# A change to a kernel

A Trainium2 kernel in raw Bass. Each change is traced through the code before it is run; then its result is given, and at the end why.

## The inputs

The reference program's inputs, by name, type and shape:

~~~text
x: float32 [64, 32, 512]
itok_B_3_7: int32 [64]
itok_B_2_6: int32 [64]
L0_cond_weight: float32 [8, 512, 512]
L0_ffn_gate: float32 [8, 16]
L0_ffn_kernel: float32 [512, 512]
L0_ffn_bias: float32 [512]
L0_ffn_lora_A: float32 [16, 32, 512]
L0_ffn_lora_B: float32 [16, 512, 32]
L0_ffn_lora_A_shared: float32 [32, 512]
L0_ffn_lora_B_shared: float32 [512, 32]
L1_cond_W_gate: float32 [1376, 512]
L1_cond_W_up: float32 [1376, 512]
L1_cond_W_down: float32 [512, 1376]
L1_cond_A_gate: float32 [1, 16, 16, 512]
L1_cond_B_gate: float32 [1, 16, 1376, 16]
L1_cond_A_up: float32 [1, 16, 16, 512]
L1_cond_B_up: float32 [1, 16, 1376, 16]
L1_cond_A_down: float32 [1, 16, 16, 1376]
L1_cond_B_down: float32 [1, 16, 512, 16]
L1_ffn_W: float32 [512, 512]
L1_ffn_b: float32 [512]
L1_ffn_A: float32 [64, 512]
L1_ffn_B: float32 [512, 64]
L1_ffn_gate_w: float32 [4, 512]
L1_ffn_gate_b: float32 [4]
~~~

## The kernel

This version passes the check below. Parts that the changes do not touch are left out, as marked.

~~~python
from contextlib import ExitStack
import numpy as np
import concourse.bass as bass
from concourse import mybir
F32 = mybir.dt.float32
F32R = mybir.dt.float32r
I32 = mybir.dt.int32
U32 = mybir.dt.uint32
ACT = mybir.ActivationFunctionType
ALU = mybir.AluOpType
AX = mybir.AxisListType
P = 128
ITEMS, ITEM_T, D = 64, 32, 512
TOKENS = ITEMS * ITEM_T
C = D // P
N_COND = 8
GROUPS, N_LORA, RANK0 = 8, 16, 32
BI = 4
BT = BI * ITEM_T
NBLK = (ITEMS + N_COND * (BI - 1)) // BI
SLOTS = NBLK * BI
F = 1376
NF = -(-F // P)
N_ADP, RANK1 = 16, 16
GI = P // RANK1
GT = GI * ITEM_T
RANKS = (8, 16, 32, 64)
RMAX = RANKS[-1]
NR = len(RANKS)
RS = RMAX + NR
LINKS = 9 + NR
SORTED = 23
TB = 512
NTB = TOKENS // TB
NGT = TB // GT
SUB = TB // P
UNROLL = 4
RING = 4
AHEAD = RING
GPB = TB * GROUPS // TOKENS
R2 = GPB * RANK0
STAB = 3 * P
FIX = 3 * D
CONST_W = {
# ... lines 45 to 48 left out
CONST_AT = {}
# ... lines 50 to 53 left out
CONST_N = _at
CONST_EARLY = CONST_AT["item_mask"]
def constants():
    c = np.zeros((P, CONST_N), np.float32)
    def put(name, a):
        a = np.asarray(a, np.float32)
        a = a.reshape(a.shape[0], -1)
        c[:a.shape[0], CONST_AT[name]:CONST_AT[name] + a.shape[1]] = a
# ... lines 62 to 67 left out
    put("before", np.arange(ITEMS)[:, None] < np.arange(ITEMS)[None])
    put("item_no", np.broadcast_to(np.arange(ITEMS)[:, None], (ITEMS, P)))
    put("adapter_no", np.broadcast_to(np.arange(N_COND), (P, N_COND)))
    put("adapter_eighth", np.broadcast_to(np.arange(N_COND) / N_COND, (P, N_COND)))
    put("fours", np.broadcast_to(BI * np.arange(ITEMS // BI), (P, ITEMS // BI)))
    e = np.arange(N_COND)
    put("earlier", np.broadcast_to((e[None] < e[:, None]).reshape(1, -1), (P, N_COND ** 2)))
    put("slot_no", np.broadcast_to(np.arange(SLOTS), (P, SLOTS)))
    put("dummy", np.broadcast_to(ITEMS + np.arange(SLOTS), (P, SLOTS)))
    put("quadrant", p // ITEM_T == np.arange(BI)[None])
    put("row_in_item", p % ITEM_T)
    put("chunk_row", np.broadcast_to(np.append(np.arange(NF) * N_ADP * RANK1, 0), (P, NF + 1)))
    put("rank_row", p % RANK1)
    return c
def two_layers(nc, a, out):
    with ExitStack() as ctx:
        base = -(-nc.sbuf_base // 64) * 64
        top = {"at": base}
        def sb(name, shape, dt, at=None):
            size = 4 * int(np.prod(shape[1:]))
            if at is None:
                at = top["at"]
                top["at"] = at + -(-size // 32) * 32
            return nc.alloc_sbuf_tensor_at(name, list(shape), dt, offset=at)
        def pair(name, shape):
            return sb(name + "_hi", shape, F32R), sb(name + "_lo", shape, F32R)
        def psum(name, shape):
            return ctx.enter_context(nc.psum_tensor(name, list(shape), F32))
        def sem(name):
            return ctx.enter_context(nc.semaphore(name))
# ... lines 98 to 184 left out
        tok_at = top["at"]
        tok = sb("tok", [P, SUB, D], F32)
        tokf = sb("x_t", [P, C, TB], F32, at=tok_at)
        ht_hi, ht_lo = pair("ht", [P, C, TB])
# ... lines 189 to 194 left out
        r64_lo = sb("r64_lo", [RMAX, TB], F32R)
        fix = sb("fix", [P, NGT, FIX], F32)
        at_hi, at_lo = pair("at", [P, 2, D])
        tm_at = top["at"]
# ... lines 199 to 203 left out
        be = sb("be", [2 * R2, D], F32R, at=be_at)
        bd_hi, bd_lo = pair("bd", [P, NGT, D])
        gu_raw = sb("gu_raw", [P, 2 * D], F32)
        gu_at = top["at"]
        gu_hi, gu_lo = pair("gu", [P, 2, 2 * D])
        dn_raw = sb("dn_raw", [P, D], F32)
        dn_hi, dn_lo = pair("dn", [P, 2, D])
        ab = sb("ab", [P, 2, NGT, STAB], F32)
        bu_hi, bu_lo = pair("bu", [P, 2, NGT, 2 * P])
        ad_hi, ad_lo = pair("ad", [P, 2, NGT * P])
        scores_at = top["at"]
# ... lines 215 to 219 left out
        r64 = sb("r64", [2 * R2, TB], F32, at=r64_at)
        soft = sb("soft", [P, 12, SUB, NR], F32)
        mexp = sb("mexp", [P, SUB, RMAX], F32, at=tm_at)
        main_top = top["at"]
        assert main_top <= nc.sbuf_usable_end
# ... lines 225 to 234 left out
        A_BANK = (psT, psG, psT, psX)
        def cst(name, rows=P):
            return const[0:rows, CONST_AT[name]:CONST_AT[name] + CONST_W[name]]
        h0_dram = nc.dram_tensor("h0_scratch", [TOKENS + SLOTS * ITEM_T, D], F32, kind="Internal").ap()
        names = """ids0_in const_in shared_in gate_in small_in lora_a_in lora_b_in kraw_in late_in
# ... lines 240 to 243 left out
            w_hi_s w_lo_s xs_in0 xs_in1 xs_in2 xs_in3 xs_ps xs_hi xs_lo c_ps c_out c_st0 c_st1 c_st2 c_st3
            wf_hi_s wf_lo_s rb_lo_s
            h0_in h0t_ps h0t_hi h0t_lo ae_s be_s ae_l be_l x_in t0_ps t0_m t0_hi t0_lo x1_ps x1_f x1_hi_s x1_lo_s
            idx_b fix_in at_ps at_hi_s at_lo_s tg_ps tg_m tg_hi_s tg_lo_s bd_hi_s bd_lo_s
            idx_r gu_in dn_in ab_in0 ab_in1 gu_hi_s gu_lo_s bu_hi_s bu_lo_s dn_hi_s dn_lo_s
            ad_ps ad_hi_s ad_lo_s gate_ps up_ps silu_s act_f_s act_hi_s act_lo_s td_ps dn_ps
            td_m td_hi_s td_lo_s h_ps h_hi_s h_lo_s r_ps r_sb sc_ps sc_v exp_s soft_v mexp_s mask_ps
            xa_m xa_hi xa_lo lin_ps x1_sum_s out_ps out_v out_st""".split()
        S = {n: sem(n) for n in names}
        block = ctx.enter_context(nc.Block())
        def value(eng, count):
            return count if isinstance(count, int) else eng.to_reg(count)
        def alone(eng):
            eng.wait_ge(S["const_in"], 16)
        def last(fc, before=0):
            return isinstance(fc, int) and fc == NF - 1 - before
        def chunks(eng, body, head, tail):
            rounds = (NF - head - tail) // UNROLL
            for fc in range(head):
                body(fc, fc // 2, fc % 2)
            with eng.Fori(0, rounds) as i:
                for k in range(head, head + UNROLL):
                    body(UNROLL * i + k, UNROLL // 2 * i + k // 2, k % 2)
            for fc in range(head + UNROLL * rounds, NF):
                body(fc, fc // 2, fc % 2)
        def multiplied(eng):
            eng.wait_ge(S["c_ps"], NBLK)
        def scattered(eng):
            for ring in range(RING):
                eng.wait_ge(S[f"c_st{ring}"], 16 * len(range(ring, NBLK, RING)))
        def token_blocks(eng, body):
            with eng.Fori(0, NTB - 1) as t:
                body(t, True)
            body(NTB - 1, False)
        def ae_of(t):
            return a_eff[:, :, bass.ds(t * R2, R2)].unsqueeze(2).broadcast_to([P, C, 2, R2])
        def doubled(ae):
            return ae[:].rearrange("p c (k n) -> p c k n", k=2)
        @block.sync
        def _(sp):
# ... lines 284 to 289 left out
            def load_w(k):
                e = sp.value_load(w_order[0:1, k:k + 1], min_val=0, max_val=N_COND - 1)
                sp.dma_start(w_raw[:, k, :], a["cond_w"][bass.ds(e, 1), :, :].rearrange("e p n -> (e p) n")
                             ).then_inc(S[f"w_in{k}"], 16)
# ... lines 294 to 308 left out
            scattered(sp)
            h0_rows = h0_dram[0:TOKENS, :].rearrange("(t s p) d -> t p s d", s=SUB, p=P)
            def load_h0(t):
                sp.wait_ge(S["x1_hi_s"], C * t)
                sp.wait_ge(S["x1_lo_s"], C * t)
                sp.dma_start(tok[:], h0_rows[bass.ds(t, 1)].rearrange("t p s d -> (t p) s d")
                             ).then_inc(S["h0_in"], 16)
            def load_x(t):
                sp.wait_ge(S["h0t_ps"], C * t + C)
                sp.dma_start(tokf[:], a["x_t"][bass.ds(t, 1), :, :].rearrange("t p (c n) -> (t p) c n", c=C)
                             ).then_inc(S["x_in"], 16)
            load_h0(0)
            load_x(0)
            def body(t, more):
                def load_gu(fc, n):
                    sp.wait_ge(S["gu_hi_s"], n)
                    sp.wait_ge(S["gu_lo_s"], n)
                    sp.dma_start(gu_raw[:], a["gu"][bass.ds(fc, 1), :, :].rearrange("f p n -> (f p) n")
                                 ).then_inc(S["gu_in"], 16)
                def load(fc, j, par):
                    n = NF * t + fc
                    if not last(fc):
                        load_gu(fc + 1, n + 1)
                    sp.wait_ge(S["dn_hi_s"], n)
                    sp.wait_ge(S["dn_lo_s"], n)
                    sp.dma_start(dn_raw[:], a["dn"][bass.ds(fc, 1), :, :].rearrange("f p n -> (f p) n")
                                 ).then_inc(S["dn_in"], 16)
                load_gu(0, NF * t)
                chunks(sp, load, 2, 1)
                if more:
                    load_h0(t + 1)
                    load_x(t + 1)
                for o in range(C):
                    count = value(sp, C * t + o + 1)
                    alone(sp)
                    sp.wait_ge(S["out_v"], count)
                    sp.dma_start(out[bass.ds(t, 1), :, o * TB:o * TB + TB].rearrange("t p n -> (t p) n"), ob[:, o, :]
                                 ).then_inc(S["out_st"], 16)
# ... lines 347 to 349 left out
        def _(pool):
            def low(dst, x, hi, s):
                pool.tensor_tensor(dst, x, hi, ALU.subtract).then_inc(s, 1)
            def gather(b):
                ring = b % RING
                pool.indirect_dma_start(xs[:, ring, :], None, a["x"], bass.IndirectOffsetOnAxis(idx_g[:, b:b + 1], 0)
                                        ).then_inc(S[f"xs_in{ring}"], 16)
            def scatter(b):
                ring = b % RING
                pool.indirect_dma_start(h0_dram, bass.IndirectOffsetOnAxis(idx_s[:, b:b + 1], 0), h0[:, ring, :], None
                                        ).then_inc(S[f"c_st{ring}"], 16)
            pool.wait_ge(S["idx_ready"], 1)
            for b in range(RING):
                gather(b)
            for b in range(RING, RING + AHEAD):
                pool.wait_ge(S["xs_ps"], b - RING + 1)
                gather(b)
            for b in range(NBLK):
                pool.wait_ge(S["c_out"], b + 1)
                scatter(b)
                if b + RING + AHEAD < NBLK:
                    pool.wait_ge(S["xs_ps"], b + AHEAD + 1)
                    gather(b + RING + AHEAD)
            pool.wait_ge(S["ae_s"], 1)
            low(doubled(ae_lo), ae_of(0), doubled(ae_hi), S["ae_l"])
            multiplied(pool)
            pool.wait_ge(S["idx_tab_ready"], 1)
            def rows(fc, par, n):
                pool.tensor_copy(idx_row[:, par, :].unsqueeze(2), idx_blk[:, :, bass.ds(fc, 1)]
                                 ).then_inc(S["idx_r"], 1)
                count = value(pool, n + 1)
                alone(pool)
                pool.wait_ge(S["idx_r"], count)
                for g in range(NGT):
                    pool.indirect_dma_start(ab[:, par, g, :], None, a["ab"],
                                            bass.IndirectOffsetOnAxis(idx_row[:, par, g:g + 1], 0)
                                            ).then_inc(S[f"ab_in{par}"], 16)
            def open_block(t):
                even, odd, fixed = (value(pool, 16 * NGT * k * t) for k in (NF // 2 + 1, NF // 2, 1))
                alone(pool)
                pool.wait_ge(S["ab_in0"], even)
                pool.wait_ge(S["ab_in1"], odd)
                pool.wait_ge(S["fix_in"], fixed)
                pool.tensor_copy(idx_blk[:], idx_tab[:, bass.ds(t * NGT, NGT), :]).then_inc(S["idx_b"], 1)
                copied, turned, split = value(pool, t + 1), value(pool, 4 * t), value(pool, t)
                alone(pool)
                pool.wait_ge(S["idx_b"], copied)
                pool.wait_ge(S["at_ps"], turned)
                pool.wait_ge(S["bd_hi_s"], split)
                pool.wait_ge(S["bd_lo_s"], split)
                for g in range(NGT):
                    pool.indirect_dma_start(fix[:, g, :], None, a["fix"],
                                            bass.IndirectOffsetOnAxis(idx_blk[:, g, NF:NF + 1], 0)
                                            ).then_inc(S["fix_in"], 16)
                if isinstance(t, int):
                    scattered(pool)
                    pool.wait_ge(S["beff_ps"], NTB // 2)
                used = value(pool, NF * t)
                alone(pool)
                pool.wait_ge(S["bu_hi_s"], used)
                pool.wait_ge(S["bu_lo_s"], used)
                pool.wait_ge(S["ad_ps"], used)
                rows(0, 0, NF * t)
                rows(1, 1, NF * t + 1)
                if not isinstance(t, int):
                    pool.wait_ge(S["ae_s"], t + 1)
                    low(doubled(ae_lo), ae_of(t), doubled(ae_hi), S["ae_l"])
            open_block(0)
            pool.wait_ge(S["lb_lo_s"], 1)
            pool.wait_ge(S["wf_hi_s"], 1)
            low(wf_lo[:], wf_raw[:], wf_hi[:], S["wf_lo_s"])
            pool.wait_ge(S["wf_hi_s"], 2)
            low(ra_lo[:], ra_raw[:], ra_hi[:], S["wf_lo_s"])
            pool.wait_ge(S["wf_lo_s"], 1)
            def body(t, more):
                def low_gu(par, n):
                    pool.wait_ge(S["gu_hi_s"], n + 1)
                    low(gu_lo[:, par, :], gu_raw[:], gu_hi[:, par, :], S["gu_lo_s"])
                    pool.wait_ge(S["bu_hi_s"], n + 1)
                    low(bu_lo[:, par], ab[:, par, :, P:STAB], bu_hi[:, par], S["bu_lo_s"])
                low_gu(0, NF * t)
                pool.wait_ge(S["bd_hi_s"], t + 1)
                low(bd_lo[:], fix[:, :, 2 * D:FIX], bd_hi[:], S["bd_lo_s"])
                def step(fc, j, par):
                    n = NF * t + fc
                    if not last(fc):
                        low_gu(1 - par, n + 1)
                    pool.wait_ge(S["dn_hi_s"], n + 1)
                    low(dn_lo[:, par, :], dn_raw[:], dn_hi[:, par, :], S["dn_lo_s"])
                    if not last(fc) and not last(fc, 1):
                        used = value(pool, n + 1)
                        alone(pool)
                        pool.wait_ge(S["bu_hi_s"], used)
                        pool.wait_ge(S["bu_lo_s"], used)
                        pool.wait_ge(S["ad_ps"], used)
                        rows(fc + 2, par, n + 2)
                chunks(pool, step, 1, 2)
                if more:
                    open_block(t + 1)
            token_blocks(pool, body)
        @block.scalar
        def _(act):
            def high(dst, x, s):
                act.activation(dst, x, ACT.Copy).then_inc(s, 1)
            act.wait_ge(S["shared_in"], 16)
            high(sh_hi[:], sh[:], S["sh_hi_s"])
            for c in range(C):
                act.wait_ge(S["kern_ps"], c + 1)
                act.activation(kfold[:, c, :], psD[:, c, :], ACT.Copy).then_inc(S["kfold_s"], 1)
            def high_w(e):
                act.wait_ge(S[f"w_in{e}"], 16)
                high(w_hi[:, e, :], w_raw[:, e, :], S["w_hi_s"])
            def high_xs(b):
                act.wait_ge(S["xs_ps"], b + 1)
                if b >= AHEAD:
                    act.wait_ge(S["c_ps"], b - AHEAD + 1)
                high(xs_hi[:, b % AHEAD, :], (psG, psU)[b % 2][:], S["xs_hi"])
            high_w(0)
            high_xs(0)
            high_xs(1)
            high_w(1)
            high_xs(2)
            high_xs(3)
            high_w(2)
            high_w(3)
            for b in range(NBLK):
                if b + AHEAD < NBLK:
                    high_xs(b + AHEAD)
                if b + AHEAD < N_COND:
                    high_w(b + AHEAD)
                if b == 12:
                    act.wait_ge(S["kern_f"], 1)
                    act.wait_ge(S["lora_a_in"], 16)
                    high(la_hi[:], lora_a[:], S["la_hi_s"])
            act.wait_ge(S["gsel_f"], 1)
            high(g_hi[:], gsel[:], S["g_hi_s"])
            multiplied(act)
            act.wait_ge(S["lora_b_in"], 16)
            high(lb_hi[:], lora_b[:], S["lb_hi_s"])
            for j in range(2):
                act.wait_ge(S["aeff_ps"], j + 1)
                act.activation(a_eff[:, 2 * j:2 * j + 2, :],
                               (psG if j == 0 else psU)[:].rearrange("p (c n) -> p c n", c=2), ACT.Copy
                               ).then_inc(S["aeff_done"], 1)
            act.wait_ge(S["aeff_done"], 2)
            high(doubled(ae_hi), ae_of(0), S["ae_s"])
            high(k_hi[:], kraw[:], S["kern_hi"])
            act.wait_ge(S["late_in"], 64)
            high(wf_hi[:], wf_raw[:], S["wf_hi_s"])
            high(ra_hi[:], ra_raw[:], S["wf_hi_s"])
            high(rb[:], rb_raw[:], S["wf_hi_s"])
            for j in range(NTB // 2):
                act.wait_ge(S["beff_ps"], j + 1)
                act.activation(b_eff[:, 2 * j, :], psD[0:R2, j, :], ACT.Copy).then_inc(S["beff_even"], 1)
            act.wait_ge(S["beff_even"], 1)
            high(be[0:R2], b_eff[:, 0, :], S["be_s"])
            def high_h0(t):
                act.wait_ge(S["lin_ps"], t)
                for c in range(C):
                    act.wait_ge(S["h0t_ps"], C * t + c + 1)
                    high(ht_hi[:, c, :], H0_BANK[c][:], S["h0t_hi"])
            high_h0(0)
            def body(t, more):
                act.wait_ge(S["t0_m"], t + 1)
                high(r64_hi[:], r64[:], S["t0_hi"])
                def high_gu(par, n, free, gathers):
                    act.wait_ge(S["gu_in"], 16 * (n + 1))
                    act.wait_ge(S["up_ps"], free)
                    high(gu_hi[:, par, :], gu_raw[:], S["gu_hi_s"])
                    act.wait_ge(S[f"ab_in{par}"], 16 * NGT * gathers)
                    high(bu_hi[:, par], ab[:, par, :, P:STAB], S["bu_hi_s"])
                high_gu(0, NF * t, NF * t, (NF // 2 + 1) * t + 1)
                act.wait_ge(S["fix_in"], 16 * NGT * (t + 1))
                act.wait_ge(S["h_ps"], C * t)
                high(bd_hi[:], fix[:, :, 2 * D:FIX], S["bd_hi_s"])
                for o in range(C):
                    act.wait_ge(S["x1_f"], C * t + o + 1)
# ... lines 527 to 537 left out
                high(at_hi[:, 1, :], A_BANK[3][:], S["at_hi_s"])
                def step(fc, j, par):
                    n = NF * t + fc
                    first = isinstance(fc, int) and fc == 0
                    if not last(fc):
                        high_gu(1 - par, n + 1, n, (NF // 2 + par) * t + j + par + 1)
                    if first:
                        act.wait_ge(S["tg_m"], 2 * t + 2)
                        high(tg_hi[:, 1, :], tm[:], S["tg_hi_s"])
                    act.wait_ge(S["ad_ps"], n + 1)
                    act.wait_ge(S["dn_ps"], n if first else n - 1)
                    high(ad_hi[:, par, :], psX[:, 0:NGT * P], S["ad_hi_s"])
                    act.wait_ge(S["dn_in"], 16 * (n + 1))
                    high(dn_hi[:, par, :], dn_raw[:], S["dn_hi_s"])
                    act.wait_ge(S["gate_ps"], n + 1)
                    act.wait_ge(S["act_f_s"], n)
                    act.activation(silu[:], psG[:], ACT.Silu).then_inc(S["silu_s"], 1)
                    act.wait_ge(S["act_f_s"], n + 1)
                    high(act_hi[:, par, :], act_f[:], S["act_hi_s"])
                chunks(act, step, 1, 1)
                act.wait_ge(S["td_m"], t + 1)
                high(td_hi[:], tm[:], S["td_hi_s"])
# ... lines 560 to 570 left out
                act.wait_ge(S["sc_v"], t + 1)
                act.activation(soft[:, 2], soft[:, 1], ACT.Exp).then_inc(S["exp_s"], 1)
                act.wait_ge(S["xa_m"], t + 1)
                high(r64_hi[0:RMAX], r64[0:RMAX], S["xa_hi"])
# ... lines 575 to 579 left out
        def _(dve):
            def low(dst, x, hi, s):
                dve.tensor_tensor(dst, x, hi, ALU.subtract).then_inc(s, 1)
            done = [0]
            def then(ins):
                done[0] += 1
                ins.then_inc(S["sort_v"], 1)
                dve.wait_ge(S["sort_v"], done[0])
            dve.wait_ge(S["ids0_in"], 16)
            then(dve.tensor_copy(ids0f[:], ids0[:]))
            dve.wait_ge(S["sh_hi_s"], 1)
            low(sh_lo[:], sh[:], sh_hi[:], S["sh_lo_s"])
            dve.wait_ge(S["const_in"], 16)
            dve.tensor_scalar(onehot[:], cst("adapter_no", ITEMS), ids0f[:], None, ALU.is_equal
                              ).then_inc(S["ids_f"], 1)
            dve.wait_ge(S["sort_ps1"], 1)
            then(dve.tensor_tensor(over[:], psX[0:ITEMS, N_COND:2 * N_COND].unsqueeze(2)
                                   .broadcast_to([ITEMS, N_COND, ITEMS // BI]),
                                   cst("fours", ITEMS).unsqueeze(1).broadcast_to([ITEMS, N_COND, ITEMS // BI]),
                                   ALU.is_gt))
            then(dve.tensor_reduce(nblk[:], over[:], AX.X, ALU.add))
            then(dve.tensor_tensor(earlier[:], nblk[:].unsqueeze(1).broadcast_to([ITEMS, N_COND, N_COND]),
                                   cst("earlier", ITEMS).rearrange("p (a b) -> p a b", a=N_COND), ALU.mult))
            then(dve.tensor_reduce(start[:], earlier[:], AX.X, ALU.add))
# ... lines 604 to 610 left out
            square = [ITEMS, N_COND, N_COND]
            then(dve.tensor_tensor(ahead[:], key[:].unsqueeze(1).broadcast_to(square),
                                   key[:].unsqueeze(2).broadcast_to(square), ALU.is_lt))
            then(dve.tensor_reduce(w_slot[:], ahead[:], AX.X, ALU.add))
            square[0] = 1
            then(dve.tensor_tensor(at_slot[:], w_slot[0:1].unsqueeze(1).broadcast_to(square),
                                   cst("adapter_no", 1).unsqueeze(2).broadcast_to(square), ALU.is_equal))
            then(dve.tensor_tensor(order_n[:], at_slot[:], cst("adapter_no", 1).unsqueeze(1).broadcast_to(square),
                                   ALU.mult))
            then(dve.tensor_reduce(order_f[:], order_n[:], AX.X, ALU.add))
# ... lines 621 to 625 left out
            then(dve.tensor_tensor(item_s[:], item_g[:], dummy[:], ALU.add))
            quad = cst("quadrant").unsqueeze(1).broadcast_to([P, NBLK, BI])
            dve.tensor_tensor(sel_g[:], item_g[:].rearrange("p (b j) -> p b j", j=BI), quad, ALU.mult)
            then(dve.tensor_tensor(sel_s[:], item_s[:].rearrange("p (b j) -> p b j", j=BI), quad, ALU.mult))
# ... lines 630 to 638 left out
            def low_w(e):
                dve.wait_ge(S["w_hi_s"], e + 1)
                low(w_lo[:, e, :], w_raw[:, e, :], w_hi[:, e, :], S["w_lo_s"])
            def low_xs(b):
                dve.wait_ge(S["xs_hi"], b + 1)
                low(xs_lo[:, b % AHEAD, :], (psG, psU)[b % 2][:], xs_hi[:, b % AHEAD, :], S["xs_lo"])
            def evacuate(b):
                dve.wait_ge(S["c_ps"], b + 1)
                if b >= RING:
                    dve.wait_ge(S[f"c_st{b % RING}"], 16 * (b // RING))
                dve.tensor_copy(h0[:, b % RING, :], psD[:, b % 4, :]).then_inc(S["c_out"], 1)
            low_w(0)
            low_xs(0)
            low_xs(1)
            low_w(1)
            low_xs(2)
            low_xs(3)
            low_w(2)
            low_w(3)
            for b in range(NBLK):
                evacuate(b)
                if b + AHEAD < NBLK:
                    low_xs(b + AHEAD)
                if b + AHEAD < N_COND:
                    low_w(b + AHEAD)
                if b == 9:
                    dve.wait_ge(S["kraw_in"], 16)
                    dve.wait_ge(S["kfold_s"], C)
                    dve.tensor_tensor(kraw[:], kfold[:], kraw[:], ALU.add).then_inc(S["kern_f"], 1)
                if b == 14:
                    dve.wait_ge(S["la_hi_s"], 1)
                    low(la_lo[:], lora_a[:], la_hi[:], S["la_lo_s"])
                if b == NBLK - AHEAD:
                    dve.wait_ge(S["gate_in"], 16)
                    dve.wait_ge(S["xs_ps"], NBLK)
                    dve.tensor_tensor(gsel[:].rearrange("p k (g r) -> p (k g) r", r=RANK0),
                                      cst("delta").unsqueeze(1).broadcast_to([P, 4 * GROUPS, RANK0]),
                                      gate_v[:].rearrange("p k g -> p (k g)").unsqueeze(2)
                                      .broadcast_to([P, 4 * GROUPS, RANK0]), ALU.mult).then_inc(S["gsel_f"], 1)
                if b == NBLK - AHEAD + 1:
                    dve.wait_ge(S["g_hi_s"], 1)
                    low(g_lo[:], gsel[:], g_hi[:], S["g_lo_s"])
                if b == 11:
                    dve.wait_ge(S["small_in"], 48)
                    dve.tensor_copy(ids1f[:], ids1[:]).then_inc(S["idx_v"], 1)
                    dve.wait_ge(S["idx_v"], 1)
                    dve.tensor_scalar(idx_base[:], ids1f[:], float(RANK1), cst("rank_row"), ALU.mult, ALU.add
                                      ).then_inc(S["idx_v"], 1)
                    dve.wait_ge(S["idx_v"], 2)
                    dve.tensor_tensor(idx_tab[:], idx_base[:].unsqueeze(2).broadcast_to([P, GROUPS, NF + 1]),
                                      cst("chunk_row").unsqueeze(1).broadcast_to([P, GROUPS, NF + 1]), ALU.add
                                      ).then_inc(S["idx_tab_ready"], 1)
            dve.wait_ge(S["lb_hi_s"], 1)
            low(lb_lo[:], lora_b[:], lb_hi[:], S["lb_lo_s"])
            dve.wait_ge(S["kern_hi"], 1)
            low(k_lo[:], kraw[:], k_hi[:], S["kern_lo"])
            for j in range(NTB // 2):
                dve.wait_ge(S["beff_ps"], j + 1)
                dve.tensor_copy(b_eff[:, 2 * j + 1, :], psD[R2:2 * R2, j, :]).then_inc(S["beff_odd"], 1)
            def low_h0(t, c):
                dve.wait_ge(S["h0t_hi"], C * t + c + 1)
                low(ht_lo[:, c, :], H0_BANK[c][:], ht_hi[:, c, :], S["h0t_lo"])
            dve.wait_ge(S["wf_hi_s"], 3)
            low(rb[RMAX:2 * RMAX], rb_raw[RMAX:2 * RMAX], rb[RMAX:2 * RMAX], S["rb_lo_s"])
            for c in range(C):
                low_h0(0, c)
            def body(t, more):
                def low_at(k):
                    dve.wait_ge(S["at_hi_s"], 4 * t + k + 1)
                    low(at_lo[:, k % 2, :], A_BANK[k][:], at_hi[:, k % 2, :], S["at_lo_s"])
                dve.wait_ge(S["t0_ps"], t + 1)
                dve.tensor_tensor(r64[:], psX[:], cst("group_mask"), ALU.mult).then_inc(S["t0_m"], 1)
                dve.wait_ge(S["be_s"], t + 1)
                low(be[R2:2 * R2].unsqueeze(1), b_eff[:, bass.ds(t, 1), :], be[0:R2].unsqueeze(1), S["be_l"])
                dve.wait_ge(S["t0_hi"], t + 1)
                low(r64_lo[:], r64[0:R2], r64_hi[0:R2], S["t0_lo"])
                dve.wait_ge(S["x_in"], 16 * (t + 1))
                dve.wait_ge(S["x1_sum_s"], C * t)
                for o in range(C):
                    dve.wait_ge(S["x1_ps"], C * t + o + 1)
                    dve.scalar_tensor_tensor(out=tokf[:, o, :], in0=psD[:, o, :], scalar=bias[:, o:o + 1],
                                             in1=tokf[:, o, :], op0=ALU.add, op1=ALU.add).then_inc(S["x1_f"], 1)
                    dve.wait_ge(S["x1_hi_s"], C * t + o + 1)
                    low(x1_lo[:, o, :], tokf[:, o, :], x1_hi[:, o, :], S["x1_lo_s"])
                    if o < 2:
                        low_at(o)
                def masked(ps, s):
                    dve.tensor_tensor(tm[:].rearrange("p (g n) -> p g n", g=NGT),
                                      ps.rearrange("p (g n) -> p g n", g=NGT),
                                      cst("item_mask").unsqueeze(1).broadcast_to([P, NGT, GT]),
                                      ALU.mult).then_inc(s, 1)
                def ranks(k):
                    dve.wait_ge(S["tg_ps"], 2 * t + k + 1)
                    masked(psD[:, k, :], S["tg_m"])
                    if k == 0:
                        low_at(2)
                    dve.wait_ge(S["tg_hi_s"], 2 * t + k + 1)
                    low(tg_lo[:, k, :], tm[:], tg_hi[:, k, :], S["tg_lo_s"])
                ranks(0)
                low_at(3)
                dve.wait_ge(S["tg_lo_s"], 2 * t + 1)
                ranks(1)
                def step(fc, j, par):
                    n = NF * t + fc
                    dve.wait_ge(S["ad_hi_s"], n + 1)
                    low(ad_lo[:, par, :], psX[:, 0:NGT * P], ad_hi[:, par, :], S["ad_lo_s"])
                    dve.wait_ge(S["silu_s"], n + 1)
                    dve.wait_ge(S["up_ps"], n + 1)
                    dve.wait_ge(S["act_lo_s"], n)
                    dve.tensor_tensor(act_f[:], psU[:], silu[:], ALU.mult).then_inc(S["act_f_s"], 1)
                    dve.wait_ge(S["act_hi_s"], n + 1)
                    low(act_lo[:, par, :], act_f[:], act_hi[:, par, :], S["act_lo_s"])
                chunks(dve, step, 0, 1)
                dve.wait_ge(S["td_ps"], NF * (t + 1))
                dve.wait_ge(S["tg_lo_s"], 2 * (t + 1))
                masked(psT[:], S["td_m"])
                dve.wait_ge(S["td_hi_s"], t + 1)
                low(td_lo[:], tm[:], td_hi[:], S["td_lo_s"])
                for o in range(C):
                    dve.wait_ge(S["h_hi_s"], C * t + o + 1)
                    low(ht_lo[:, o, :], psD[:, o, :], ht_hi[:, o, :], S["h_lo_s"])
                for o in range(C):
                    dve.tensor_tensor(x1_sum[:, o, :], x1_hi[:, o, :], x1_lo[:, o, :], ALU.add
                                      ).then_inc(S["x1_sum_s"], 1)
                links = [0]
                def link(ins):
                    links[0] += 1
                    ins.then_inc(S["soft_v"], 1)
                    dve.wait_ge(S["soft_v"], LINKS * t + links[0])
                sc = soft[:, 0]
                e = soft[:, 2]
                prob = soft[:, 3]
                dve.wait_ge(S["sc_ps"], t + 1)
                link(dve.tensor_copy(sc, psG[:, 0:SUB * NR].rearrange("p (s r) -> p s r", s=SUB)))
                link(dve.tensor_reduce(soft[:, 4, :, 0], sc, AX.X, ALU.max))
                dve.tensor_tensor(soft[:, 1], sc, soft[:, 4, :, 0:1].broadcast_to([P, SUB, NR]), ALU.subtract
                                  ).then_inc(S["sc_v"], 1)
                dve.wait_ge(S["exp_s"], t + 1)
                link(dve.tensor_reduce(soft[:, 5, :, 0], e, AX.X, ALU.add))
                link(dve.reciprocal(soft[:, 5, :, 1], soft[:, 5, :, 0]))
                link(dve.tensor_tensor(prob, e, soft[:, 5, :, 1:2].broadcast_to([P, SUB, NR]), ALU.mult))
                link(dve.tensor_reduce(soft[:, 6, :, 0], prob, AX.X, ALU.max))
                link(dve.reciprocal(soft[:, 6, :, 1], soft[:, 6, :, 0]))
                dve.tensor_tensor(soft[:, 7, :, 0], soft[:, 6, :, 0], soft[:, 6, :, 1], ALU.mult)
                link(dve.tensor_tensor(soft[:, 8], prob, soft[:, 6, :, 0:1].broadcast_to([P, SUB, NR]), ALU.is_ge))
                link(dve.tensor_scalar(soft[:, 9], soft[:, 8], -1.0, 1.0, ALU.mult, ALU.add))
                link(dve.tensor_copy(soft[:, 10, :, 0], soft[:, 7, :, 0]))
                for k in range(1, NR):
                    link(dve.tensor_tensor(soft[:, 10, :, k], soft[:, 10, :, k - 1], soft[:, 9, :, k - 1], ALU.mult))
                assert links[0] == LINKS
                lo = 0
                dve.wait_ge(S["mask_ps"], SUB * t)
                for k, hi in enumerate(RANKS):
                    last = dve.tensor_copy(mexp[:, :, lo:hi],
                                           soft[:, 10, :, k:k + 1].broadcast_to([P, SUB, hi - lo]))
                    lo = hi
                    last.then_inc(S["mexp_s"], 1)
                dve.wait_ge(S["mask_ps"], SUB * (t + 1))
                dve.wait_ge(S["r_sb"], 2 * (t + 1))
                dve.tensor_tensor(r64[0:RMAX], psU[0:RMAX, :], scores[0:RMAX, :], ALU.mult).then_inc(S["xa_m"], 1)
                dve.wait_ge(S["xa_hi"], 2 * t + 1)
                low(r64_lo[:], r64[0:RMAX], r64_hi[0:RMAX], S["xa_lo"])
                dve.wait_ge(S["x1_sum_s"], C * (t + 1))
                def finish(o):
                    dve.wait_ge(S["out_ps"], C * t + o + 1)
                    dve.scalar_tensor_tensor(out=ob[:, o, :], in0=psD[:, o, :], scalar=bias[:, C + o:C + o + 1],
                                             in1=x1_sum[:, o, :], op0=ALU.add, op1=ALU.add).then_inc(S["out_v"], 1)
                for c in range(C):
                    if more:
                        low_h0(t + 1, c)
                    if c:
                        finish(c - 1)
                finish(C - 1)
            token_blocks(dve, body)
        @block.tensor
        def _(pe):
            ident = cst("ident")
            def product(ps, w, x, start, stop):
                (wh, wl), (xh, xl) = w, x
                pe.matmul(ps, wh, xh, start=start, stop=False, skip_group_check=True)
                pe.matmul(ps, wh, xl, start=False, stop=False, skip_group_check=True)
                return pe.matmul(ps, wl, xh, start=False, stop=stop, skip_group_check=True)
            def both(hi, lo, *ix):
                return hi[ix], lo[ix]
            al = slice(None)
            pe.wait_ge(S["const_in"], 16)
            pe.wait_ge(S["ids_f"], 1)
            pe.matmul(psX[0:ITEMS, 0:N_COND], cst("before", ITEMS), onehot[:], start=True, stop=True)
            pe.matmul(psX[0:ITEMS, N_COND:2 * N_COND], cst("ones", ITEMS)[:, 0:ITEMS], onehot[:],
                      start=True, stop=True).then_inc(S["sort_ps1"], 1)
            def fold(c):
                pe.wait_ge(S["sh_lo_s"], 1)
                product(psD[:, c, :], both(sh_hi, sh_lo, al, 0, slice(c * P, c * P + P)),
                        both(sh_hi, sh_lo, al, 1, al), True, True).then_inc(S["kern_ps"], 1)
            fold(0)
            fold(1)
            pe.wait_ge(S["sort_v"], 9)
            pe.matmul(psT[:, 0:SLOTS], cst("item_no", ITEMS), perm[:], start=True, stop=True)
            pe.matmul(psT[:, SLOTS:2 * SLOTS], cst("ones", ITEMS), perm[:], start=True, stop=True
                      ).then_inc(S["sort_ps2"], 1)
            fold(2)
            fold(3)
            pe.wait_ge(S["sort_v"], SORTED)
            pe.matmul(psT[0:1, 2 * SLOTS:3 * SLOTS], item_w[:], perm[:], start=True, stop=True
                      ).then_inc(S["sort_ps3"], 1)
            def turn(b):
                pe.wait_ge(S[f"xs_in{b % RING}"], 16 * (b // RING + 1))
                if b >= 2:
                    pe.wait_ge(S["xs_lo"], b - 1)
                for c in range(C):
                    mm = pe.transpose((psG, psU)[b % 2][:, c * P:c * P + P], xs[:, b % RING, c * P:c * P + P], ident)
                mm.then_inc(S["xs_ps"], 1)
            def adapter(b):
                return pe.value_load(blk_w[0:1, b * BI:b * BI + 1], min_val=0, max_val=N_COND - 1)
            def cond(b, e):
                if b < N_COND:
                    count = value(pe, e + 1)
                    alone(pe)
                    pe.wait_ge(S["w_lo_s"], count)
                else:
                    pe.wait_ge(S["w_lo_s"], N_COND)
                pe.wait_ge(S["xs_lo"], b + 1)
# ... lines 861 to 900 left out
            def turn_h0(t):
                pe.wait_ge(S["h0_in"], 16 * (t + 1))
                pe.wait_ge(S["r_sb"], 2 * t)
                pe.wait_ge(S["td_m"], t)
                for c in range(C):
                    if c == C - 1:
                        pe.wait_ge(S["xa_m"], t)
                    for s in range(SUB):
                        mm = pe.transpose(H0_BANK[c][:, s * P:s * P + P], tok[:, s, c * P:c * P + P], ident)
                    mm.then_inc(S["h0t_ps"], 1)
            turn_h0(0)
            def body(t, more):
                def turn_a(k):
                    ps = A_BANK[k]
                    for c in range(C):
                        at = (k // 2) * D + c * P
                        mm = pe.transpose(ps[:, c * P:c * P + P], fix[:, k % 2, at:at + P], ident)
                    mm.then_inc(S["at_ps"], 1)
                pe.wait_ge(S["ae_l"], t + 1)
# ... lines 920 to 942 left out
                def ranks(k):
                    pe.wait_ge(S["at_lo_s"], 4 * t + 2 * k + 2)
                    for cs in ((0, 1, 2), (3,)):
                        for g in range(NGT):
                            cols = slice(g * GT, g * GT + GT)
                            for c in cs:
                                if k == 0 and g == 0:
                                    pe.wait_ge(S["x1_lo_s"], C * t + c + 1)
                                mm = product(psD[:, k, cols], both(at_hi, at_lo, al, g, slice(c * P, c * P + P)),
                                             both(x1_hi, x1_lo, al, c, cols), g == 0 and c == 0, c == C - 1)
                    mm.then_inc(S["tg_ps"], 1)
# ... lines 954 to 956 left out
                def down(par, n, opens, closes):
# ... lines 958 to 964 left out
                    mm.then_inc(S["td_ps"], 1)
                    pe.wait_ge(S["dn_lo_s"], n)
                    for o in range(C):
                        mm = product(psD[:, o, :], both(dn_hi, dn_lo, al, par, slice(o * P, o * P + P)),
                                     both(act_hi, act_lo, al, par, al), opens, False)
                    mm.then_inc(S["dn_ps"], 1)
                def step(fc, j, par):
                    n = NF * t + fc
                    first = isinstance(fc, int) and fc == 0
                    def turn_down():
                        pe.wait_ge(S["ad_lo_s"], n)
                        for g in range(NGT):
                            mm = pe.transpose(psX[:, g * P:g * P + P], ab[:, par, g, 0:P], ident)
                        mm.then_inc(S["ad_ps"], 1)
                    def gate_or_up(k, ps):
                        for c in range(C):
                            at = k * D + c * P
                            product(ps[:], both(gu_hi, gu_lo, al, par, slice(at, at + P)),
                                    both(x1_hi, x1_lo, al, c, al), c == 0, False)
                    pe.wait_ge(S["bu_hi_s"], n + 1)
                    if not first:
                        turn_down()
                    pe.wait_ge(S["gu_lo_s"], n + 1)
                    pe.wait_ge(S["silu_s"], n)
                    gate_or_up(0, psG)
                    if first:
                        ranks(1)
                        turn_down()
                    pe.wait_ge(S["act_f_s"], n)
                    gate_or_up(1, psU)
                    if first:
                        pe.wait_ge(S["tg_lo_s"], 2 * t + 2)
                    pe.wait_ge(S["bu_lo_s"], n + 1)
                    for k, (ps, s) in enumerate(((psG, "gate_ps"), (psU, "up_ps"))):
                        for g in range(NGT):
                            cols = slice(g * GT, g * GT + GT)
                            mm = product(ps[:, cols], both(bu_hi, bu_lo, al, par, g, slice(k * P, k * P + P)),
                                         both(tg_hi, tg_lo, al, k, cols), False, True)
                        mm.then_inc(S[s], 1)
                    if not first:
                        down(1 - par, n, isinstance(fc, int) and fc == 1, False)
                chunks(pe, step, 2, 1)
                down((NF - 1) % 2, NF * (t + 1), False, True)
                pe.wait_ge(S["td_hi_s"], t + 1)
                pe.wait_ge(S["td_lo_s"], t + 1)
                pe.wait_ge(S["bd_lo_s"], t + 1)
                for o in range(C):
                    for g in range(NGT):
                        cols = slice(g * GT, g * GT + GT)
                        mm = product(psD[:, o, cols], both(bd_hi, bd_lo, al, g, slice(o * P, o * P + P)),
                                     both(td_hi, td_lo, al, cols), False, True)
                    mm.then_inc(S["h_ps"], 1)
                pe.wait_ge(S["wf_lo_s"], 2)
                pe.wait_ge(S["rb_lo_s"], 1)
                for c in range(C):
# ... lines 1020 to 1023 left out
                def linear(o):
                    for c in range(C):
                        mm = product(psD[:, o, :], both(wf_hi, wf_lo, al, c, slice(o * P, o * P + P)),
                                     both(ht_hi, ht_lo, al, c, al), c == 0, False)
                    return mm
# ... lines 1029 to 1031 left out
                pe.wait_ge(S["r_sb"], count)
                for s in range(SUB):
                    mm = pe.transpose(psG[:, s * NR:(s + 1) * NR], scores[RMAX:RS, s * P:(s + 1) * P],
                                      ident[RMAX:RS, RMAX:RS])
# ... lines 1036 to 1039 left out
                alone(pe)
                pe.wait_ge(S["mexp_s"], count)
                for s in range(SUB):
                    pe.transpose(psU[0:RMAX, s * P:(s + 1) * P], mexp[:, s, :], ident).then_inc(S["mask_ps"], 1)
                linear(3).then_inc(S["lin_ps"], 1)
                if more:
# ... lines 1046 to 1054 left out
def kernel(**inputs):
# ... lines 1056 to 1058 left out
    def features(w):
        *rest, f, n = w.shape
        return np.moveaxis(w.reshape(*rest, f // P, P, n), -3, -2)
    def padded(w, axis):
        width = [(0, 0)] * w.ndim
        width[axis] = (0, NF * P - F)
        return np.pad(w, width)
# ... lines 1066 to 1073 left out
    dn = padded(v["L1_cond_W_down"], 1).reshape(D, NF, P).transpose(1, 2, 0)
    ab = np.stack([
        padded(v["L1_cond_A_down"][0], 2),
        padded(v["L1_cond_B_gate"][0], 1).transpose(0, 2, 1),
        padded(v["L1_cond_B_up"][0], 1).transpose(0, 2, 1),
    ]).reshape(3, N_ADP * RANK1, NF, P).transpose(2, 1, 0, 3)
    fix = np.stack([v["L1_cond_A_gate"][0], v["L1_cond_A_up"][0], v["L1_cond_B_down"][0].transpose(0, 2, 1)], 2)
    arrays = {
        "x": x,
# ... lines 1083 to 1097 left out
        "dn": dn,
        "ab": ab.reshape(NF * N_ADP * RANK1, STAB),
        "fix": fix.reshape(N_ADP * RANK1, FIX),
    }
    arrays = {"in_" + k: np.ascontiguousarray(w) for k, w in arrays.items()}
    nc = bacc.Bacc("TRN2", target_bir_lowering=False, num_devices=1)
    drams = {k[3:]: nc.dram_tensor(k, w.shape, mybir.dt.from_np(w.dtype), kind="ExternalInput").ap()
             for k, w in arrays.items()}
    out = nc.dram_tensor("out_t", (NTB, P, C * TB), F32, kind="ExternalOutput").ap()
# ... lines 1107 to 1110 left out
~~~

## The check

Each version is built for the chip and then run in the instruction-level simulator with its race detector on. The run must end, and the outputs must be finite and agree with the reference within bounds. A version can fail by a data race, a semaphore race, a deadlock, NaN or inf, wrong values, a read of memory that it has not written, or a refusal by the build. The simulator fills memory that was never written with NaN and refuses most reads of bytes that still belong to an earlier tile.

## Change 1, to the kernel above

~~~diff
--- before.py
+++ after.py
@@ -422,20 +422,8 @@
             low(ra_lo[:], ra_raw[:], ra_hi[:], S["wf_lo_s"])
             pool.wait_ge(S["wf_lo_s"], 1)
             def body(t, more):
-                def low_gu(par, n):
-                    pool.wait_ge(S["gu_hi_s"], n + 1)
-                    low(gu_lo[:, par, :], gu_raw[:], gu_hi[:, par, :], S["gu_lo_s"])
-                    pool.wait_ge(S["bu_hi_s"], n + 1)
-                    low(bu_lo[:, par], ab[:, par, :, P:STAB], bu_hi[:, par], S["bu_lo_s"])
-                low_gu(0, NF * t)
-                pool.wait_ge(S["bd_hi_s"], t + 1)
-                low(bd_lo[:], fix[:, :, 2 * D:FIX], bd_hi[:], S["bd_lo_s"])
                 def step(fc, j, par):
                     n = NF * t + fc
-                    if not last(fc):
-                        low_gu(1 - par, n + 1)
-                    pool.wait_ge(S["dn_hi_s"], n + 1)
-                    low(dn_lo[:, par, :], dn_raw[:], dn_hi[:, par, :], S["dn_lo_s"])
                     if not last(fc) and not last(fc, 1):
                         used = value(pool, n + 1)
                         alone(pool)
@@ -722,6 +710,11 @@
                     low(x1_lo[:, o, :], tokf[:, o, :], x1_hi[:, o, :], S["x1_lo_s"])
                     if o < 2:
                         low_at(o)
+                def low_gu(par, n):
+                    dve.wait_ge(S["gu_hi_s"], n + 1)
+                    low(gu_lo[:, par, :], gu_raw[:], gu_hi[:, par, :], S["gu_lo_s"])
+                    dve.wait_ge(S["bu_hi_s"], n + 1)
+                    low(bu_lo[:, par], ab[:, par, :, P:STAB], bu_hi[:, par], S["bu_lo_s"])
                 def masked(ps, s):
                     dve.tensor_tensor(tm[:].rearrange("p (g n) -> p g n", g=NGT),
                                       ps.rearrange("p (g n) -> p g n", g=NGT),
@@ -734,21 +727,28 @@
                         low_at(2)
                     dve.wait_ge(S["tg_hi_s"], 2 * t + k + 1)
                     low(tg_lo[:, k, :], tm[:], tg_hi[:, k, :], S["tg_lo_s"])
+                low_gu(0, NF * t)
                 ranks(0)
                 low_at(3)
                 dve.wait_ge(S["tg_lo_s"], 2 * t + 1)
                 ranks(1)
+                dve.wait_ge(S["bd_hi_s"], t + 1)
+                low(bd_lo[:], fix[:, :, 2 * D:FIX], bd_hi[:], S["bd_lo_s"])
                 def step(fc, j, par):
                     n = NF * t + fc
+                    if not last(fc):
+                        low_gu(1 - par, n + 1)
                     dve.wait_ge(S["ad_hi_s"], n + 1)
                     low(ad_lo[:, par, :], psX[:, 0:NGT * P], ad_hi[:, par, :], S["ad_lo_s"])
+                    dve.wait_ge(S["dn_hi_s"], n + 1)
+                    low(dn_lo[:, par, :], dn_raw[:], dn_hi[:, par, :], S["dn_lo_s"])
                     dve.wait_ge(S["silu_s"], n + 1)
                     dve.wait_ge(S["up_ps"], n + 1)
                     dve.wait_ge(S["act_lo_s"], n)
                     dve.tensor_tensor(act_f[:], psU[:], silu[:], ALU.mult).then_inc(S["act_f_s"], 1)
                     dve.wait_ge(S["act_hi_s"], n + 1)
                     low(act_lo[:, par, :], act_f[:], act_hi[:, par, :], S["act_lo_s"])
-                chunks(dve, step, 0, 1)
+                chunks(dve, step, 1, 2)
                 dve.wait_ge(S["td_ps"], NF * (t + 1))
                 dve.wait_ge(S["tg_lo_s"], 2 * (t + 1))
                 masked(psT[:], S["td_m"])
@@ -789,10 +789,10 @@
                 lo = 0
                 dve.wait_ge(S["mask_ps"], SUB * t)
                 for k, hi in enumerate(RANKS):
-                    last = dve.tensor_copy(mexp[:, :, lo:hi],
-                                           soft[:, 10, :, k:k + 1].broadcast_to([P, SUB, hi - lo]))
+                    copied = dve.tensor_copy(mexp[:, :, lo:hi],
+                                             soft[:, 10, :, k:k + 1].broadcast_to([P, SUB, hi - lo]))
                     lo = hi
-                    last.then_inc(S["mexp_s"], 1)
+                    copied.then_inc(S["mexp_s"], 1)
                 dve.wait_ge(S["mask_ps"], SUB * (t + 1))
                 dve.wait_ge(S["r_sb"], 2 * (t + 1))
                 dve.tensor_tensor(r64[0:RMAX], psU[0:RMAX, :], scores[0:RMAX, :], ALU.mult).then_inc(S["xa_m"], 1)
~~~

### Trace

1. The diff, hunk by hunk.
   - Pool `body`: removes `low_gu`, the `bd_lo` split and the `dn_lo` split. Pool keeps only `rows` and `open_block`. Semaphores: `gu_lo_s`, `bu_lo_s`, `bd_lo_s`, `dn_lo_s`.
   - DVE `body`: adds `low_gu(par, n)`, writing `gu_lo` and `bu_lo`.
   - DVE: adds `low_gu(0, NF * t)` before `ranks(0)`, the `bd_lo` split after `ranks(1)`, and `low_gu(1 - par, n + 1)` and `dn_lo` in `step`. `chunks(dve, step, 0, 1)` becomes `1, 2`.
   - DVE: the local `last` becomes `copied`.

2. Names. `step` on DVE now calls `last(fc)`. The old local `last = dve.tensor_copy(...)` would have made `last` a variable of `body`, unset at that call. The rename leaves the outer function visible, and `copied.then_inc(S["mexp_s"], 1)` keeps the increment.

3. Loop counts. NF = ceil(1376/128) = 11. `chunks(dve, step, 1, 2)`: rounds = (11-1-2)//4 = 2. fc 0 is static, the Fori covers 1..4 and 5..8, and 9 and 10 are static. Parities are 0, then 1,0,1,0 twice, then 1,0. `last(10)` holds, so `low_gu` runs for chunk 0 before the loop and for 1..10 from steps 0..9: 11 increments per block, the count that PE, SP and Pool wait for.

4. Does the first block start? ACT runs `high_gu(0, ...)` before its x1 loop, so `gu_hi_s` and `bu_hi_s` reach 1 without any new DVE work. DVE reaches `low_gu(0, 0)` after the x1 loop. PE's step 0 waits `gu_lo_s` ≥ 1 and then does `ranks(1)`. DVE `ranks(1)` also needs `tg_hi_s` ≥ 2, which ACT gives after `high_gu(1, ...)`. That needs gu load 1, for which SP waits `gu_lo_s` ≥ 1, already given. `low_at(3)` also precedes. The start goes through.

5. A middle trip, t = 0, fc = 5, n = 5. DVE `low_gu(0, 6)` waits `gu_hi_s` ≥ 7. ACT's `high_gu` needs `up_ps` ≥ 5, which are chunks 0..4, plus `gu_in` ≥ 112, whose load needs `gu_lo_s` ≥ 6, from DVE step 4. The gather of chunk 6 was issued in Pool step 4 after `bu_lo_s` ≥ 5 and `ad_ps` ≥ 5. Then DVE waits `ad_hi_s` ≥ 6; ACT wants `dn_ps` ≥ 4, PE's `down` of chunk 3, whose `dn_lo` and `act_lo` come from DVE step 3. `dn_hi_s` ≥ 6 follows dn load 5, for which SP needs `dn_lo_s` ≥ 5. No edge points to a later DVE instruction.

6. The end of a block. fc = 10 skips `low_gu`; PE's last `down` waits `dn_lo_s` ≥ 11(t+1), given in step 10. PE waits `bd_lo_s` ≥ t+1, given after `ranks(1)`. Pool's `open_block(t + 1)` waits `bd_lo_s` ≥ t+1 and `bu_lo_s` ≥ 11(t+1), both given by then. A deadlock is not found.

7. Slot reuse. `gu_lo[:, par]` and `bu_lo[:, par]` of chunk n+1 overwrite chunk n-1; `gu_hi_s` ≥ n+2 follows ACT's `up_ps` ≥ n, so PE has finished chunk n-1. `dn_lo[:, par]` follows `dn_hi_s`, itself behind `dn_ps` ≥ n-1. `bd_lo` follows `bd_hi_s`, behind `h_ps` ≥ C*t. In steady state the orderings hold across engines, because they come through ACT rather than through Pool's queue.

8. Sources. `gu_raw`, `dn_raw`, `ab` and `fix` are reloaded only behind the four lo semaphores, in `load_gu`, `load`, the `rows` guard and `open_block`. These now carry DVE's completions.

9. What did the removed block inherit from Pool? Just before `body` Pool runs `low(wf_lo[:], wf_raw[:], wf_hi[:], S["wf_lo_s"])`, the `ra` split, then `pool.wait_ge(S["wf_lo_s"], 1)`. That wait holds Pool's next instructions until the `wf` split has finished. In the old code those were the writes of `gu_lo`, `bu_lo`, `bd_lo` and `dn_lo`; none of them consumes `wf_lo`. PE, its reader, has its own `pe.wait_ge(S["wf_lo_s"], 2)`. The wait therefore looks like a guard over bytes shared between the `wf` split and one of those destinations. The Trainium skill's GPSIMD page says that one Pool instruction does not hold back the next; a wait on its semaphore does.

10. Which bytes? `gu_at` is recorded right before `pair("gu", [P, 2, 2 * D])`, a sign that another buffer is laid over that area. `gu_lo` is 2*1024*4 = 8192 bytes per partition. `wf_raw`, if it matches the C × D operand that `linear` takes from `wf_hi`, is 4*512*4 = 8192 bytes. It is needed only until it is split, so it is a natural tenant of `gu_lo`. It could not lie under `gu_hi`: ACT's write there waits on nothing that follows the `wf` split. Its declaration and the use of `gu_at` are in lines left out, so the overlap is inferred from the wait.

11. Is DVE's first `gu_lo` write ordered behind Pool's `wf` split? DVE holds `wf_hi_s` ≥ 3, which is ACT's work and not Pool's. `gu_hi_s` ≥ 1 rests on the SP load and `up_ps` ≥ 0. `t0_ps` rests on `ae_l` ≥ 1, which Pool gives before the split. Even `bu_hi_s` ≥ 1 and 2 rest only on `rows(0, ...)` and `rows(1, ...)`, issued in `open_block(0)` before it. The first Pool work behind the guard is `rows(2, ...)`, too late for chunks 0 and 1. PE's wait on `wf_lo_s` stands at the end of the block. So the printed lines show no edge from Pool's read of `wf_raw` to DVE's first lo writes, and the guard stays behind on a queue that no longer makes them.

12. Legality of the moved operations. Each is a subtract over SBUF tensors spanning the same 128 partitions, with the F32R output already used by other DVE splits. The skill's VectorE page makes two SBUF inputs safe when they start in the same quadrant, as here. SBUF use does not grow.

13. Weighing. Counts, parities, slot reuse and progress close. The riskiest new access is DVE's write of `gu_lo[:, 0, :]` at t = 0 against Pool's read of `wf_raw`, for which `pool.wait_ge(S["wf_lo_s"], 1)` was the guard and now guards nothing on DVE. The race depends on an overlap declared in unseen lines, but the wait has no other visible purpose. The forecast is a data race in the first token block, with a pass if the buffers turn out to be apart.

Verdict before the run: it fails with a data race (chance of passing: 36 in 100).

### Result

The version failed with a data race.

~~~text
RaceCondition: Single-core race (core 0)
WRITE(gu_lo_143) without proper synchronization with prior op READ(wf_raw_163) which is Pool instruction #60, but this WRITE is only synchronized with Pool instructions through #54.
Prior Instruction I-822 :  PL TensorTensor wait:S[wf_hi_s]>=1 out=[dt.float32r@wf_lo_60_set:[[2048, 128], [1, 2048]]] in=[dt.float32@wf_raw_163_set:[[2048, 128], [1, 2048]], dt.float32r@wf_hi_116_set:[[2048, 128], [1, 2048]]] op=AluOpType.subtract  update:S[wf_lo_s]++1
Current Instruction I-2093 : DVE TensorTensor wait:S[gu_hi_s]>=R[DVE_tmp_2090] out=[dt.float32r@gu_lo_143_set:[[2048, 128], [1, 1024]]] in=[dt.float32@gu_raw_141_set:[[1024, 128], [1, 1024]], dt.float32r@gu_hi_142_set:[[2048, 128], [1, 1024]]] op=AluOpType.subtract  update:S[gu_lo_s]++1
~~~

## Trying a fix

Steps 9 to 11 found this fault: Pool #60, the `wf` split I-822, reads `wf_raw` with no edge to DVE's `gu_lo` write I-2093, covered only through #54. A repair must give DVE a wait on `wf_lo_s` before `body`; count 2 also covers the `ra_raw` split behind it.

~~~diff
--- before.py
+++ after.py
@@ -810,4 +810,5 @@
                         finish(c - 1)
                 finish(C - 1)
+            dve.wait_ge(S["wf_lo_s"], 2)
             token_blocks(dve, body)
         @block.tensor
~~~

One wait before the loop orders every moved split behind both Pool reads. `wf_lo_s` reaches exactly 2, the total PE also waits for, and Pool gives both increments after `open_block(0)`, which asks nothing of DVE's `body`, so no cycle should appear. The remaining risk is another overlay under `bu_lo`, `dn_lo` or `bd_lo` in left-out lines; the scatter and `beff_ps` guards already reach DVE through `h0_in` and its own waits. Chance of passing: 88 in 100.

The patched version passed the check.

The run confirms that a DVE wait on `wf_lo_s` before `body` closes the reported race and shows no second fault; the patched version was not run on a chip. The patch cures the fault and keeps every moved split on DVE. Count 2 asks for more than the reported pair needs, since the first increment marks the `wf` split. The try's words that the wait must stand before `body` are too strict: by the code, a place inside `body`, before `low_gu(0, NF * t)`, would also do, because the reported pair only needs the wait ahead of the first `gu_lo` write. No run tested that place.

## Why change 1 failed

The rule that decides comes from the code and the message: a wait holds only the queue that executes it. In the passing kernel Pool made both accesses, with its own wait between them; the change moved the write and left the wait.

The Trainium skill's architecture page calls unsynchronised access by two engines to one memory a real hazard. A chip on which DVE arrives first would split overwritten weights into `wf_lo`, giving wrong values in `linear`. No run shows how often that would happen.

The trace in hindsight. Step 9 decided it, asking what the stranded `pool.wait_ge(S["wf_lo_s"], 1)` had guarded; step 11 then found no edge from Pool's split to DVE's write. Recounted: NF 11, two rounds of four, 11 increments per block, `gu_in` 112 for chunk 6, and 8192 bytes for each buffer. Step 10 rested on left-out declarations, and inferred the overlap from the wait, `gu_at` and the sizes; the message settles it by pairing `gu_lo` with `wf_raw`. The patched version also supports steps 4 to 8, that the block starts, progresses and reuses its slots safely in the simulator.

To carry over. When writes move from one engine's queue to another, list every wait that stood before them on the old queue, including those outside the moved block, and find what bytes each guarded. A wait whose semaphore the moved code never consumes may be protecting overlaid memory.
